# A change to a kernel

A Trainium2 kernel in raw Bass. Each change is traced through the code before it is run; then its result is given, and at the end why.

## The inputs

The reference program's inputs, by name, type and shape:

~~~text
L0_attn_hidden_states: float32 [1, 2048, 512]
L0_attn_q_w: float32 [512, 512]
L0_attn_q_b: float32 [512]
L0_attn_k_w: float32 [512, 512]
L0_attn_k_b: float32 [512]
L0_attn_v_w: float32 [512, 512]
L0_attn_v_b: float32 [512]
L0_attn_o_w: float32 [512, 512]
L0_attn_o_b: float32 [512]
L0_ffn_sw1: float32 [256, 512]
L0_ffn_swg: float32 [256, 512]
L0_ffn_sw2: float32 [512, 256]
L0_ffn_rw1: float32 [16, 256, 128]
L0_ffn_rwg: float32 [16, 256, 128]
L0_ffn_rw2: float32 [16, 128, 256]
L0_ffn_Wg: float32 [16, 512]
L0_ffn_Wdown: float32 [128, 512]
L0_ffn_Wup: float32 [512, 128]
L0_ffn_biases: float32 [16]
L1_attn_w_qkv: float32 [512, 1536]
L1_attn_w_out: float32 [512, 512]
L1_attn_q_gamma: float32 [32]
L1_attn_k_gamma: float32 [32]
L1_ffn_w_router: float32 [512]
L1_ffn_wq: float32 [512, 2048]
L1_ffn_bq: float32 [2048]
L1_ffn_wk: float32 [512, 1024]
L1_ffn_bk: float32 [1024]
L1_ffn_wv: float32 [512, 1024]
L1_ffn_bv: float32 [1024]
L1_ffn_wo: float32 [2048, 512]
L1_ffn_w_gate: float32 [512, 2048]
L1_ffn_w_up: float32 [512, 2048]
L1_ffn_w_down: float32 [2048, 512]
L1_ffn_ln1_w: float32 [512]
L1_ffn_ln2_w: float32 [512]
~~~

## The kernel

This version passes the check below. Parts that the changes do not touch are left out, as marked.

~~~python
from contextlib import ExitStack
import numpy as np
import concourse.bass as bass
from concourse import mybir
P = 128
F32 = mybir.dt.float32
F32R = mybir.dt.float32r
BF16 = mybir.dt.bfloat16
U32 = mybir.dt.uint32
I32 = mybir.dt.int32
ALU = mybir.AluOpType
ACT = mybir.ActivationFunctionType
AX = mybir.AxisListType.X
T = 2048
D = 512
NT = T // P
NC = D // P
TB = 512
NB = T // TB
BT = TB // P
BANK = 512
# ... lines 22 to 36 left out
        self.eng, self.sem, self.n = eng, sem, 0
# ... lines 38 to 42 left out
    last = None
# ... lines 44 to 47 left out
        last = pe.matmul(out, al, bh, start=False, stop=stop and end, **kw)
    return last
def mm32(pe, out, parts, start=True, stop=True, **kw):
    last = None
    for n, (a, b) in enumerate(parts):
        last = pe.matmul(out, a, b, start=start and n == 0, stop=stop and n == len(parts) - 1, **kw)
# ... lines 54 to 97 left out
    def __init__(self, G, M, tag, jobs, cols=1024, ring=2, stage=None, first=0, held=0):
        self.ring, self.first, self.held = ring, first, held
# ... lines 100 to 112 left out
    def load(self, queue, first=0, end=None):
# ... lines 114 to 136 left out
def stage_keys(nc, G, I, S, weights):
# ... lines 138 to 149 left out
    G.wt_out = G.sem("kv_wtout")
    RING = 4
# ... lines 152 to 156 left out
    with ExitStack() as stack:
# ... lines 158 to 169 left out
        def eT(b):
            return X[0:EXPERTS, b * BT, :]
        def wT(b):
            return X[0:EXPERTS, b * BT + 1, :]
# ... lines 174 to 200 left out
        def _(pe):
# ... lines 202 to 220 left out
            def values(t):
                if t >= 1:
                    pe.wait_ge(v_ready, t)
                mm3(pe, pss[V], [(x(t, c), w("v", c)) for c in range(NC)]).then_inc(v_mm, 1)
            def logits(b):
                if b >= 1:
                    pe.wait_ge(p1, b)
                pe.wait_ge(lo_ready, (b + 1) * BT)
# ... lines 229 to 231 left out
            def sums_of(t):
                pe.wait_ge(kp_ready, t + 1)
                pe.wait_ge(v_ready, t + 1)
                for g in range(NC):
                    last = pe.matmul(sum_of(g), kp[:, t % 2, g * P:(g + 1) * P], vv[:, t % 2, g, :],
                                     start=t == 0 and g in (0, NC - 1), stop=t == NT - 1, skip_group_check=True)
                last.then_inc(kv_done, 1)
# ... lines 239 to 243 left out
            for t in range(NT):
# ... lines 245 to 249 left out
                values(t)
                if t >= 1:
                    sums_of(t - 1)
# ... lines 253 to 259 left out
                if t == GATES:
                    pe.wait_ge(p1, NB)
                    for n in range(NT):
                        cols = slice((n % BT) * P, (n % BT + 1) * P)
                        last = pe.transpose(pss[SMALL][:, n * EXPERTS:(n + 1) * EXPERTS], eT(n // BT)[:, cols],
                                            G.ident[0:EXPERTS, 0:EXPERTS])
                    last.then_inc(ez_mm, 1)
                if TURNED <= t:
                    b = t - TURNED
                    if b < NB:
                        pe.wait_ge(gate_done, 1)
                        wait(pe, wt_sb, b)
                        for k in range(BT):
                            last = pe.transpose(pss[SMALL][0:EXPERTS, k * P:(k + 1) * P], gw[:, b * BT + k, :], G.ident[:, :])
                        last.then_inc(wt_mm, 1)
            sums_of(NT - 1)
# ... lines 276 to 339 left out
        def _(dve):
# ... lines 341 to 351 left out
            def scales(g):
# ... lines 353 to 355 left out
                dve.scalar_tensor_tensor(shift[:, cols], mv[:, cols, 0], -1.0, rstd[:, cols], ALU.mult, ALU.mult
# ... lines 357 to 361 left out
            def gates():
# ... lines 363 to 376 left out
                chain.done(dve.tensor_tensor(gw[:, :, :], gp[:, :, :], grep[:, :, :], ALU.mult))
                chain.done(dve.reduce_sum(gsum[:, :], gw[:, :, :], axis=AX))
                chain.done(dve.reciprocal(ginv[:, :], gsum[:, :]))
                chain.done(dve.tensor_scalar(ginv[:, :], ginv[:, :], ROUTE_SCALE, None, ALU.mult))
                dve.tensor_tensor(gz[:, :, :], gp[:, :, :], ginv[:, :].unsqueeze(2).to_broadcast([P, NT, EXPERTS]),
                                  ALU.mult).then_inc(share_ready, 1)
            def roots():
# ... lines 384 to 387 left out
                chain.done(dve.tensor_tensor(gbias[:, :, :], gbias[:, :, :], gz[:, :, :], ALU.mult))
                chain.done(dve.tensor_tensor(groot[:, :, :], groot[:, :, :], gbias[:, :, :], ALU.add))
                dve.scalar_tensor_tensor(gw[:, :, :], groot[:, :, :], 0.5, grep[:, :, :], ALU.mult, ALU.mult
# ... lines 391 to 430 left out
        G.sum_of = sum_of
# ... lines 432 to 439 left out
def stage_experts(nc, G, I, S):
# ... lines 441 to 444 left out
    sums = G.sem("ex_sums")
    U = 2 * NB
    W = 2 * HID + 2 * LAT
    RING = 4
    LATE = 3
    with ExitStack() as stack:
# ... lines 451 to 462 left out
        G.acc = acc
# ... lines 464 to 486 left out
        def _(pe):
# ... lines 488 to 496 left out
            def gates(i, k):
# ... lines 498 to 503 left out
                if isinstance(i, int) and i == 0 and k == 0:
                    pe.wait_ge(sums, 1)
# ... lines 506 to 588 left out
        def _(dve):
            for g in range(NC):
                dve.tensor_tensor(G.kvb[:, g, :], G.sum_of(g)[:, 0:P], G.headmask[:, :], ALU.mult)
            for g in range(NC):
                last = dve.tensor_tensor(G.ksb[:, g, :], G.headmask[:, 0:P:HD],
                                         G.sum_of(g)[:, P:P + 1].to_broadcast([P, P // HD]), ALU.mult)
            last.then_inc(sums, 1)
# ... lines 596 to 599 left out
            def weigh(i, k):
# ... lines 601 to 606 left out
                dve.scalar_tensor_tensor(rw[:, k % 2, :], gate[k % 2][:, :], 0.0, wb[:, par, b * TB:(b + 1) * TB],
                                         ALU.max, ALU.mult).then_inc(rw_done, 1)
            def hidden(i, k):
# ... lines 610 to 613 left out
                dve.tensor_tensor(h[:, k % RING, :], up[k % 2][:, :], tt[:, k % 2, :], ALU.mult).then_inc(h_done, 1)
# ... lines 615 to 622 left out
                        queries.low(dve, QUERIES_AT.index(k), QUERIES_AT.index(k) + 1)
            looped(dve, EXPERTS // 2, body)
def stage_attend0(nc, G, I):
    q_mm, e_done, r_done, qp_done, z_mm, zi_done, zs_mm, at_done, link, b_in = (
        G.sem("at_" + n) for n in ("q_mm", "e", "r", "qp", "z_mm", "zi", "zs_mm", "at", "link", "b_in"))
    n_done, nqb_done, sums_made, pair_done, second_done = (G.sem("at_" + n) for n in ("n", "nqb", "sums", "pair", "second"))
    turned, kv_hi, kv_lo, m_mm, m_hi, m_lo = (G.sem("at_" + n) for n in ("turned", "kv_hi", "kv_lo", "m_mm", "m_hi", "m_lo"))
    G.u_mm = G.sem("o0_u_mm")
    acc_hi, acc_lo = G.sem("at_acc_hi"), G.sem("at_acc_lo")
    with ExitStack() as stack:
        M = Memory(nc, stack, "at_")
        qh, ql = G.wqh, G.wql
        oh, ol = M.sb("oh", [P, NC * D], F32R), M.sb("ol", [P, NC * D], F32R)
# ... lines 636 to 642 stand in the diff
        kvTh, kvTl = M.sb("kvTh", [P, NC, P], F32R), M.sb("kvTl", [P, NC, P], F32R)
        pair32, pairsel = M.sb("pair32", [P, NC, P]), M.sb("pairsel", [P, NC, P], F32R)
        second4, second = M.sb("second4", [P, NC]), M.sb("second", [P, 1])
        ks64 = M.sb("ks64", [P, NC, 2 * HD])
        zi = M.sb("zi", [P, TB])
        zh, zz = M.sb("zh", [P, TB], F32R), M.sb("zz", [P, 2, TB], F32R)
        G.clear_semaphores()
        block = stack.enter_context(nc.Block())
        UN = NB * NC
        TURN = 7
        def chunk(c):
            return slice(c * D, (c + 1) * D)
        def spread_bank(n):
# ... lines 656 to 661 left out
        def _(pe):
# ... lines 663 to 673 left out
            def sums(b):
                wait(pe, zi_done, b - 1)
                if b == TURN - 6:
                    pe.wait_ge(kv_lo, 1)
                for g in range(NC):
                    n = b * NC + g
                    pe.wait_ge(qp_done, n + 1)
                    if n == 0:
                        pe.wait_ge(sums_made, 5)
                    last = pe.matmul(G.ps[6 + b % 2][(g % 2) * 2 * HD:(g % 2 + 1) * 2 * HD, :], ks64[:, g, :], G.X[:, n, :],
                                     start=g < 2, stop=g >= 2)
                last.then_inc(z_mm, 1)
# ... lines 686 to 697 left out
            def folded(g):
                if g == 0:
                    pe.wait_ge(acc_lo, NB)
                    weights.ready(pe, 0)
                    pe.wait_ge(kv_lo, 1)
                wait(pe, m_lo, g - 1)
                mm3(pe, G.ps[2 + g % 2][:, :], [((kvTh[:, g, :], kvTl[:, g, :]), (oh[:, chunk(g)], ol[:, chunk(g)]))]
                    ).then_inc(m_mm, 1)
            def spread(b, g):
                n = b * NC + g
                if b < NB - 1:
                    wait(pe, at_done, n - 1)
                elif g >= 2:
                    pe.wait_ge(at_done, n - 3)
                if n == 0:
                    pe.wait_ge(acc_lo, 2)
                    pe.wait_ge(pair_done, 4)
                if g == 0:
                    pe.wait_ge(zi_done, b + 1)
                pe.matmul(spread_bank(n), pairsel[:, g, :], zz[:, b % 2, :], start=True, stop=True).then_inc(zs_mm, 1)
            for g in range(NC):
                queries(0, g)
                if g == 1:
                    turns()
            for b in range(NB - 1):
                for g in range(NC):
                    queries(b + 1, g)
                    if b >= 1:
                        spread(b - 1, g)
                    if g == 0:
                        sums(b)
            folded(0)
            folded(1)
            spread(NB - 2, 0)
# ... lines 732 to 749 stand in the diff
                act.activation(G.acch[:, b * TB:(b + 1) * TB], G.acc[b][:, :], ACT.Copy).then_inc(acc_hi, 1)
            act.wait_ge(b_in, 16)
            act.mul(nqb[:, :], qb[:, :], -1.0).then_inc(nqb_done, 1)
            act.wait_ge(nqb_done, 1)
            def features(b):
                for g in range(NC):
                    n = b * NC + g
                    act.wait_ge(q_mm, n + 1)
                    wait(act, qp_done, n - 1)
                    act.activation(e[:, n % 2, :], G.ps[4 + n % 2][:, :], ACT.Relu, bias=nqb[:, g:g + 1],
                                   scale=-1.0).then_inc(n_done, 1)
                    act.wait_ge(n_done, n + 1)
                    act.activation(e[:, n % 2, :], e[:, n % 2, :], ACT.Exp, scale=-1.0).then_inc(e_done, 1)
# ... lines 763 to 766 left out
            for b in range(NB - 1):
                features(b + 1)
                weights.high(act, cuts[b], cuts[b + 1])
# ... lines 770 to 774 left out
        def _(pool):
# ... lines 776 to 778 left out
            sums = G.ksb[:, :, :].rearrange("p (a b) j -> p a b j", b=2)
            for a in range(2):
                for m in (0, HD // 2):
                    pool.tensor_copy(twos[:, a, :, m + 4 * a:m + 4 * a + 4], sums[:, a, :, :]).then_inc(sums_made, 1)
# ... lines 783 to 796 left out
        def _(dve):
# ... lines 798 to 807 left out
            def inverses(b):
                dve.wait_ge(z_mm, b + 1)
                wait(dve, zs_mm, (b - 1) * NC)
                chain.done(dve.tensor_scalar_add(zi[:, :], G.ps[6 + b % 2], RMS_EPS))
                chain.done(dve.reciprocal(zi[:, :], zi[:, :]))
                chain.done(dve.tensor_copy(zh[:, :], zi[:, :]))
                if b == 0:
                    dve.wait_ge(second_done, 3)
                    chain.done(dve.reduce_sum(second[:, :], second4[:, :], axis=AX))
                dve.scalar_tensor_tensor(zz[:, b % 2, :], raw(zh[:, :]), second[:, :], zi[:, :], ALU.mult, ALU.add
                                         ).then_inc(zi_done, 1)
            def weighed(b, g):
                n = b * NC + g
                dve.wait_ge(zs_mm, n + 1)
                dve.tensor_tensor(G.X[:, n, :], spread_bank(n), G.X[:, n, :], ALU.mult).then_inc(at_done, 1)
            def folded(g):
                dve.wait_ge(m_hi, g + 1)
                dve.tensor_tensor(ql[:, chunk(g)], G.ps[2 + g % 2][:, :], raw(qh[:, chunk(g)]), ALU.subtract).then_inc(m_lo, 1)
            for g in range(NC):
                feature(0, g)
            dve.wait_ge(kv_hi, 1)
            dve.tensor_tensor(kvTl[:, :, :], G.ps[TURN].rearrange("p (g n) -> p g n", g=NC), raw(kvTh[:, :, :]), ALU.subtract
# ... lines 830 to 850 stand in the diff
    names = ("r", "t", "h", "hh", "hl", "ath", "atl", "o_mm", "x1")
    r_done, t_done, h_done, hh_done, hl_done, ath_done, atl_done, o_mm, x1_done = (G.sem("o0_" + n) for n in names)
    u_mm = G.u_mm
    x_in = [G.sem(f"o0_x_in{n}") for n in range(2)]
    xb_done, b_in, q_mm, kh_done, kl_done = (G.sem("o0_" + n) for n in ("xb", "b_in", "q_mm", "kh", "kl"))
    k_in = [G.sem(f"o0_k_in{c}") for c in range(NC)]
    kp_high, kp_low = G.sem("o0_kp_high"), G.sem("o0_kp_low")
    POOLED = 2
    var_ready, sd_ready, rstd_ready, xn_ready, xt_ready, hi_ready, lo_ready, res_ready, link = (
        G.sem("b_" + n) for n in ("var", "sd", "rstd", "xn", "xt", "hi", "lo", "res", "link"))
    wr_in, sc_done, r_stored, plus_ready = (G.sem("b_" + n) for n in ("wr_in", "sc", "r_stored", "plus"))
    RING = 4
    xn_stored = [G.sem(f"b_xn_stored{n}") for n in range(RING)]
    with ExitStack() as stack:
# ... lines 865 to 881 left out
        xn, wr, weighed = M.sb("xn", [P, RING, D]), M.sb("wr", [P, D]), M.sb("weighed", [P, D], BF16)
# ... lines 883 to 947 left out
        def _(pool):
# ... lines 949 to 952 left out
            def table(n):
                k, m = n // 2, n % 2
                pool.wait_ge(G.tab_in, 48)
                pool.tensor_tensor(G.tab[:, k, m, :, :], cs[m][:, :, :],
                                   gam[:, k, m, :].unsqueeze(1).to_broadcast([P, NT, HD]), ALU.mult).then_inc(G.tables, 1)
# ... lines 958 to 973 left out
        def _(pe):
# ... lines 975 to 984 left out
            def output(t):
                b, k = t // BT, t % BT
# ... lines 987 to 1017 left out
            for b in range(NB):
# ... lines 1019 to 1022 left out
                for k in range(BT):
                    t = b * BT + k
# ... lines 1025 to 1032 left out
        def _(act):
# ... lines 1034 to 1039 left out
            def highs(n):
                b, half = n // 2, n % 2
                act.wait_ge(h_done, n + 1)
                wait(act, o_mm, (b - 1) * BT)
# ... lines 1044 to 1059 left out
            def residual(t):
                act.wait_ge(xn_ready, t + 1)
                act.wait_ge(plus_ready, t + 1)
                act.activation(G.X[:, t, :], G.X[:, t, :], ACT.Identity, bias=shift[:, t % 2:t % 2 + 1],
                               scale=plus[:, t % 2:t % 2 + 1]).then_inc(res_ready, 1)
# ... lines 1065 to 1082 left out
            for t in range(NT):
                b, k = t // BT, t % BT
# ... lines 1085 to 1097 left out
                residual(t)
# ... lines 1099 to 1102 left out
        def _(dve):
            chain = Chain(dve, link)
            def gated(n):
                dve.wait_ge(t_done, n + 1)
                dve.wait_ge(u_mm, 2 * n + 2)
                dve.tensor_tensor(r[n % 2], G.ps[gate_bank(n) + 1][:, :], r[n % 2], ALU.mult).then_inc(h_done, 1)
# ... lines 1109 to 1118 left out
            def total(t):
                dve.wait_ge(o_mm, t + 1)
                dve.wait_ge(xb_done, t + 1)
                dve.wait_ge(atl_done, (t // BT + 1) * NC)
# ... lines 1123 to 1129 left out
            def scales(t):
# ... lines 1131 to 1134 left out
                dve.scalar_tensor_tensor(shift[:, s], mv[:, 0:1], -1.0, rstd[:, s], ALU.mult, ALU.mult
# ... lines 1136 to 1147 left out
            def score(t):
# ... lines 1149 to 1152 left out
                dve.scalar_tensor_tensor(weighed[:, :], xn[:, t % RING, :], 1.0, wr[:, :], ALU.mult, ALU.mult,
# ... lines 1154 to 1164 left out
            for t in range(NT):
                b, k = t // BT, t % BT
# ... lines 1167 to 1187 left out
def stage_qkv(nc, G, I, S):
# ... lines 1189 to 1194 left out
    G.qk_out, G.v_out = qk_out, v_out
    with ExitStack() as stack:
# ... lines 1197 to 1218 left out
        G.last_heads, G.last_values = store_heads, last_values
# ... lines 1220 to 1222 left out
        def _(sp):
# ... lines 1224 to 1236 left out
            for t in range(NT):
# ... lines 1238 to 1243 left out
                if t == BT:
# ... lines 1245 to 1250 left out
                if t % BT == 1 and t > BT:
                    first_pair(t // BT - 1)
# ... lines 1253 to 1255 left out
        def _(pe):
# ... lines 1257 to 1279 left out
            def values(t):
                wait(pe, v_sb, t - 1)
                if t == 0:
                    for c in range(NC):
                        pe.wait_ge(vwl_done, c + 1)
                        last = mm3(pe, G.ps[4], [(x(0, c), (w["v"][0][:, c * D:(c + 1) * D], w["v"][1][:, c * D:(c + 1) * D]))],
                                   start=c == 0, stop=c == NC - 1)
                    last.then_inc(v_mm, 1)
                else:
                    product(t, "v", 4 + t % 2).then_inc(v_mm, 1)
# ... lines 1290 to 1292 left out
            values(0)
# ... lines 1294 to 1296 left out
            values(1)
            transposes(1)
            for t in range(3, NT):
# ... lines 1300 to 1302 left out
                if t >= 4:
                    values(t - 2)
            values(NT - 2)
            transposes(NT - 1)
            values(NT - 1)
# ... lines 1308 to 1368 left out
        def _(pool):
            pool.memset(vs[:, :, :, HD:2 * HD], 1.0).then_inc(ones_done, 1)
            for t in range(NT):
                pool.wait_ge(rs_done, t + 1)
                for k in range(2):
                    pool.wait_ge(sum_done, 2 * t + k + 1)
                    wait(pool, yt_mm, 2 * (t - 1) + k + 1)
                    pool.tensor_tensor(y[:, k, :].rearrange("p (h d) -> p h d", h=H0),
                                       t2[:, k, :].rearrange("p (h d) -> p h d", h=H0),
                                       rs[:, t % 2, k, :].unsqueeze(2).to_broadcast([P, H0, HD]), ALU.mult).then_inc(y_done, 1)
# ... lines 1379 to 1384 left out
        def _(dve):
# ... lines 1386 to 1391 left out
            def means(t):
# ... lines 1393 to 1395 left out
                dve.tensor_scalar(ms[:, :, :], ms[:, :, :], 1.0 / HD, RMS_EPS, ALU.mult, ALU.add).then_inc(ms_done, 1)
            def inverses(t):
                dve.wait_ge(sd_done, t + 1)
                wait(dve, y_done, 2 * (t - 1))
                dve.reciprocal(rs[:, t % 2, :, :], sd[:, :, :]).then_inc(rs_done, 1)
            def turned(t, k):
# ... lines 1402 to 1406 left out
                dve.tensor_tensor(t1[:, k, :].rearrange("p (h d) -> p h d", h=H0), q4,
                                  tab[:, k, 0, t, :].unsqueeze(1).to_broadcast([P, H0, HD]), ALU.mult)
                for m in range(2):
                    sin = tab[:, k, 1, t, m * half:(m + 1) * half].unsqueeze(1).to_broadcast([P, H0, half])
                    last = dve.tensor_tensor(r4[:, :, m * half:(m + 1) * half],
                                             q4[:, :, (1 - m) * half:(2 - m) * half], sin, ALU.mult)
# ... lines 1413 to 1426 left out
            inverses(0)
            turned(0, 1)
            for t in range(1, NT):
# ... lines 1430 to 1432 left out
                inverses(t)
                low(t - 1)
            low(NT - 1)
class Plan:
    def __init__(self, b):
        back = WINDOW // P
        q0, q1 = b * BT, (b + 1) * BT
# ... lines 1440 to 1442 left out
        for qt in range(q0, q1):
            first = max(0, qt - back)
            count = qt - first + 1
            pieces = max(-(-count // BT), 2 if count == BT else 1)
            cuts = [first + count * k // pieces for k in range(pieces + 1)]
            self.maxima.append((qt, list(zip(cuts, cuts[1:]))))
        self.chunks = 2 * sum(len(c) for _, c in self.maxima)
        self.back = back
def sums_of(dram, b0, b1):
    n = (b1 - b0) * H0 * TB // P
    return dram[b0:b1].rearrange("b h t -> (b h t)").rearrange("(p n) -> p n", n=n)
def spread_inverses(queue, S, b, z, sem):
    for j in range(P // HD):
        queue.dma_start(z[j * HD:(j + 1) * HD, :, :],
                        S.rden[b].rearrange("(g j) t -> j g t", j=P // HD)[j].partition_broadcast(HD)).then_inc(sem, 16)
def stage_attend1(nc, G, I, S):
    K3 = 3 * HD
    KM = K3 + 2
    plans = [Plan(b) for b in range(NB)]
    PAIRS = H0 // 2
    keys_before = [sum(len(p.keys) for p in plans[:b]) for b in range(NB)]
    KEYS = sum(len(p.keys) for p in plans)
    chunks_before = [sum(p.chunks for p in plans[:b]) for b in range(NB)]
    CHUNKS = sum(p.chunks for p in plans)
    scale = 1.0 / float(np.sqrt(HD))
    s_mm, p_done, av_mm, a_mm, a_red, m_done, mr_mm, mr_sb, o_sb, kones, link = (G.sem("l1_" + n) for n in (
        "s_mm", "p", "av_mm", "a_mm", "a_red", "m", "mr_mm", "mr_sb", "o_sb", "kones", "link"))
    q_in, k_in, v_in = ([G.sem(f"l1_{n}{k}") for k in range(2)] for n in ("q_in", "k_in", "v_in"))
# ... lines 1471 to 1476 stand in the diff
    nm_done, mh_done, cut_done = G.sem("l1_nm"), G.sem("l1_mh"), G.sem("l1_cut")
    sr_in, iota_done, se_link, sel_done, pos_mm, oh_done, pick_mm = (G.sem("se_" + n) for n in (
# ... lines 1479 to 1485 stand in the diff
        edges, cutoff, carry = M.sb("edges", [P, BANK + P]), G.stage, M.sb("carry", [P, 4, 1])
        mx, nm = M.sb("mx", [P, 2, BT, 3]), M.sb("nm", [P, 2, BT])
        mrow = M.sb("mrow", [P, BT, 2 * HD], F32R)
        M.sb("aligned", [P, 4])
        q, k = [G.q0, M.sb("q", [P, 2, T], F32R)], [G.k0, M.sb("k", [P, 2, T], F32R)]
        v0_at = nc.sbuf_base
        v = [M.sb(f"v{par}", [P, NT, 2, 2 * HD]) for par in range(2)]
        wraw = nc.alloc_sbuf_tensor_at("l1_wraw", [P, NC, D], F32, offset=v0_at)
        pt = nc.alloc_sbuf_tensor_at("l1_pt", [P, PR, 2, TB], F32, offset=G.qw_at)
        ob = M.sb("ob", [P, 2, TB])
        dn, dn2 = M.sb("dn", [P, 2 * H0 * TB // P]), M.sb("dn2", [P, H0 * TB // P])
        sr, junk, same = G.out_o1[:, :, :].rearrange("p g n -> p (g n)"), M.sb("junk", [P, 2, T], BF16), M.sb("same", [P, 2, P])
        count, rank_of, sel = M.sb("count", [P, NT, 6]), M.sb("rank", [P, NT]), M.sb("sel", [P, NT], BF16)
        place, numi, ordi = M.sb("place", [P, NT]), M.sb("numi", [P, NT], I32), M.sb("ordi", [P, SEL], I32)
        order, before = M.sb("order", [P, SEL]), M.sb("before", [P, P])
# ... lines 1501 to 1511 left out
        def _(sp):
# ... lines 1513 to 1524 left out
            def store(queue, unit_no, pair, b):
                queue.wait_ge(o_sb, unit_no + 1)
                for h in range(2):
                    rows = slice(h * 2 * HD, h * 2 * HD + HD)
                    queue.dma_start(S.o[bass.ds(pair * 2 * HD + h * HD, HD), b * TB:(b + 1) * TB], ob[rows, b % 2, :]
                                 ).then_inc(o_out[b % 2], 16)
                    one = slice(h * 2 * HD + HD, h * 2 * HD + HD + 1)
                    queue.dma_start(S.den[b, bass.ds(pair * 2 + h, 1), :], ob[one, b % 2, :]
                                 ).then_inc(o_out[b % 2], 16)
# ... lines 1534 to 1547 left out
            def body(i, first, last):
                for u in range(2 * NB):
                    par, b, _, _, no = unit(i, u)
                    if last and u == NB + 1:
                        sp.wait_ge(o_out[0], 64 * (PAIRS * NB // 2 - 1))
                        sp.wait_ge(av_mm, (PAIRS - 1) * KEYS)
                        sp.dma_start(G.out_o[:, :, :], S.o[:, 0:TB].rearrange("(g p) t -> p g t", p=P)).then_inc(out_o_in, 16)
                    if last and u == NB + 2:
                        sp.wait_ge(o_out[1], 64 * (PAIRS * NB // 2 - 1))
                        sp.dma_start(dn[:, :], sums_of(S.den, 0, 2)).then_inc(den_in, 16)
                        sp.wait_ge(rden, 1)
                        sp.dma_start(sums_of(S.rden, 0, 2), dn[:, :]).then_inc(rden_out, 16)
                        sp.wait_ge(rden_out, 16)
                        spread_inverses(sp, S, 0, G.out_z, z_in)
                        sp.wait_ge(sel_done, 1)
                        sp.dma_start(G.out_o1[:, :, :], S.o[:, TB:2 * TB].rearrange("(g p) t -> p g t", p=P)).then_inc(out_o1_in, 16)
                    if last and u == NB + 3:
                        sp.wait_ge(o_out[0], 64 * (PAIRS * NB // 2))
# ... lines 1566 to 1571 stand in the diff
                        store(sp, no, i * 2 + par, b)
                    if last and u == NB - 1:
                        sp.wait_ge(av_mm, (PAIRS - 1) * KEYS)
                        sp.dma_start(wraw[:, :, :], I["w_out"].rearrange("(c p) n -> p c n", p=P)).then_inc(w_in, 16)
                    if b == NB - 1 and not last:
                        load(i * 2 + 2 + par, par, False)
            looped(sp, PAIRS // 2, body)
            G.o_out = [(o_out[n], 64 * PAIRS * NB // 2) for n in range(2)]
            sp.wait_ge(out_o_in, 16)
            sp.wait_ge(out_o1_in, 16)
            sp.wait_ge(rden2_out, 16)
        assert KEYS % 2 == 0
        def position(u, j):
            return (u // NB) * KEYS + keys_before[u % NB] + j
# ... lines 1586 to 1599 left out
        for u in range(2 * NB):
            chunks = [(u, "chunk", h, m, c, k0, k1) for h in range(2)
                      for m, (qt, cuts) in enumerate(plans[u % NB].maxima) for c, (k0, k1) in enumerate(cuts)]
# ... lines 1603 to 1631 left out
        def _(pe):
            def maximum(i, n):
# ... lines 1634 to 1639 left out
                if kind == "chunk":
# ... lines 1641 to 1648 left out
                    qt = b * BT + m
# ... lines 1650 to 1652 left out
                else:
                    pe.wait_ge(m_done, no + 1)
                    for m in range(BT):
# ... lines 1656 to 1674 left out
            def places():
                pe.wait_ge(sel_done, 1)
                pe.wait_ge(a_red, PAIRS * CHUNKS)
                pe.wait_ge(mr_sb, PAIRS * NB * 2)
                pe.matmul(G.ps[6][:, 0:NT], G.strict[:, :], sel[:, :], start=True, stop=False, skip_group_check=True)
                for t in range(NT - 1):
                    last = pe.matmul(G.ps[6][:, t + 1:NT], onesb[:, :], sel[:, t:t + 1].to_broadcast([P, NT - 1 - t]),
                                     start=False, stop=t == NT - 2, skip_group_check=True)
                last.then_inc(pos_mm, 1)
# ... lines 1684 to 1690 left out
            def values(i, u, j):
                par, b, keys, _, no = unit(i, u)
                kt, qa, qz = plans[b].keys[j]
                n = keys + j
                if cut(b, j) is None:
                    pe.wait_ge(p_done, n + 1)
                else:
                    pe.wait_ge(cut_done, cuts_upto(i, u, j))
                if j == 0:
                    wait(pe, o_sb, no)
                    if b == 0:
                        pe.wait_ge(v_in[par], (i + 1) * 16)
                bank = G.ps[4]
                for h in range(2):
                    last = pe.matmul(bank[h * 2 * HD:(h + 1) * 2 * HD, (qa - b * BT) * P:(qz + 1 - b * BT) * P],
                                     v[par][:, kt, h, :], pt[:, step_part(b, j), h, 0:(qz - qa + 1) * P],
                                     start=j == 0, stop=j == len(plans[b].keys) - 1)
                last.then_inc(av_mm, 1)
# ... lines 1709 to 1712 left out
            def body(i, first, last):
                for u in range(2 * NB):
# ... lines 1715 to 1717 left out
                    for j in range(0, steps, 2):
# ... lines 1719 to 1722 left out
                        if end and j == PLACES:
                            places()
                        if end and j == PICKS:
# ... lines 1726 to 1733 left out
                        values(i, u, j)
                        values(i, u, j + 1)
            looped(pe, PAIRS // 2, body)
        @block.gpsimd
        def _(pool):
# ... lines 1739 to 1748 left out
            def masked(i, u, j):
# ... lines 1750 to 1755 left out
                pool.tensor_tensor(turn[:, :], before[:, 0:2], before[:, 0:2], ALU.mult)
# ... lines 1757 to 1769 left out
        def _(act):
# ... lines 1771 to 1783 left out
            def output(i, u):
                par, b, keys, _, no = unit(i, u)
                act.wait_ge(av_mm, keys + len(plans[b].keys))
                if i_at_least(i, u, 2):
                    act.wait_ge(o_out[b % 2], (i * 4 + (u // 2)) * 64)
# ... lines 1789 to 1801 left out
            def body(i, first, last):
                for u in range(2 * NB):
                    for j in range(0, len(plans[u % NB].keys), 2):
# ... lines 1805 to 1812 left out
                        if last and u == 2 * NB - 1 and j in (6, 8):
                            for g in range(j - 6, j - 4):
                                act.wait_ge(on, g + 1)
# ... lines 1816 to 1826 left out
        def _(dve):
# ... lines 1828 to 1833 left out
            def reduce(i, n):
# ... lines 1835 to 1838 left out
                qt = b * BT + m
# ... lines 1840 to 1864 left out
            def segments(t):
                cuts = sorted({*range(0, T + 1, BANK), t * P})
                return list(zip(cuts, cuts[1:]))
            def rank(t, n):
                own, pieces = G.score[:, t:t + 1], segments(t)
                if t == 0 and n == 0:
                    dve.memset(count[:, :, :], 0.0)
# ... lines 1872 to 1877 left out
                if n < len(pieces):
                    k0, k1 = pieces[n]
                    dve.tensor_scalar(junk[:, t % 2, k0:k1], sr[:, k0:k1], own, 0.0, ALU.is_ge if k1 <= t * P else ALU.is_gt,
                                      ALU.add, accum_out=count[:, t, n:n + 1])
                    return
                tokens.done(dve.scalar_tensor_tensor(same[:, t % 2, :], sr[:, t * P:(t + 1) * P], own, before[:, :],
                                                     ALU.is_equal, ALU.mult, accum_out=count[:, t, n:n + 1]))
                if t == NT - 1:
                    tokens.done(dve.reduce_sum(rank_of[:, :], count[:, :, :], axis=AX))
# ... lines 1887 to 1893 left out
            def places():
                dve.wait_ge(pos_mm, 1)
                tokens.done(dve.scalar_tensor_tensor(place[:, :], G.ps[6][:, 0:NT], 1.0, sel[:, :], ALU.add, ALU.mult))
            def onehots(tiles):
                for t in tiles:
                    dve.tensor_scalar(onehot[:, t, :], order[:, :], place[:, t:t + 1], None, ALU.is_equal
                                      ).then_inc(oh_done, 1)
            def chosen():
                dve.wait_ge(pick_mm, 1)
                tokens.done(dve.tensor_copy(picked[:, :, :], G.ps[7][:, 0:2 * NS].rearrange("p (m n) -> p m n", n=2)))
                tokens.done(dve.scalar_tensor_tensor(G.idx[:, :], picked[:, :, 0], float(P), picked[:, :, 1],
                                                     ALU.mult, ALU.add))
            for at in due(0, -1, False):
                if at[1] == MB:
                    chain.done(dve.tensor_copy(mrow[:, :, :].rearrange("p m n -> p (m n)"), edges[:, P:P + BT * 2 * HD]))
                reduce(*at)
            def body(i, first, last):
                for u in range(2 * NB):
                    for j in range(len(plans[u % NB].keys)):
                        for at in due(i, position(u, j), last) if j % 2 else ():
                            reduce(*at)
                        if first:
                            ranked(position(u, j), range(0, NT // 2), 8, 2 * KEYS - 8)
                        if last:
                            ranked(position(u, j), range(NT // 2, NT), 2, 2 * KEYS - 16)
                        if last and u == 2 * NB - 2 and j % 2 == 0 and j // 2 < NC:
                            c = j // 2
                            part = slice(c * D, (c + 1) * D)
                            dve.wait_ge(w_hi, c // 2 + 1)
                            dve.tensor_tensor(G.out_wl[:, part], wraw[:, c, :], raw(G.out_wh[:, part]), ALU.subtract
                                              ).then_inc(w_lo, 1)
                    if last and u == 2 * NB - 2:
# ... lines 1926 to 1945 stand in the diff
    ROWS = 4
    def __init__(self, G, M):
        self.xs = M.sb("xs", [P, NS, D])
        self.cs = [M.sb("routed_cos", [P, NS, HDF]), M.sb("routed_sin", [P, NS, HDF])]
        self.hn = M.sb("hn", [P, NS, D])
        self.hT_at = G.nc.sbuf_base
        self.hT = M.sb("hT", [P, NC, SEL])
        self.rows_at = G.nc.sbuf_base
        self.rows = M.sb("rows", [P, self.ROWS, D])
        self.bias_at = G.nc.sbuf_base
        self.bias = M.sb("bias", [P, (NHQ + 2 * NHK) * HDF])
        self.ring, self.ring32 = G.ring, G.ring32
        self.ln, self.sc = M.sb("ln", [P, 2, NC]), M.sb("sc", [P, NS])
# ... lines 1959 to 1966 left out
    def normalise(self, dve, chain, x, k):
        dve.tensor_tensor(self.hn[:, :, :], x, x, ALU.mult).then_inc(self.sq_done, 1)
        dve.wait_ge(self.sq_done, k + 1)
        chain.done(dve.reduce_sum(self.ms[:, :], self.hn[:, :, :], axis=AX))
        dve.tensor_scalar(self.ms[:, :], self.ms[:, :], 1.0 / D, RMS_EPS, ALU.mult, ALU.add).then_inc(self.ms_done, 1)
        dve.wait_ge(self.sd_done, k + 1)
        chain.done(dve.reciprocal(self.rs[:, :], self.sd[:, :]))
        for m in range(NS):
            dve.tensor_scalar(self.hn[:, m, :], x[:, m, :], self.rs[:, m:m + 1], None, ALU.mult).then_inc(self.hn_done, 1)
# ... lines 1976 to 1978 left out
    def transposed(self, pe, G, k):
        for m in range(NS):
            pe.wait_ge(self.hn_done, k * NS + m + 1)
            for c in range(NC):
                last = pe.transpose(G.ps[6 + m][:, c * P:(c + 1) * P], self.hn[:, m, c * P:(c + 1) * P], G.ident[:, :])
            last.then_inc(self.hT_mm, 1)
    def weigh(self, dve, G, k):
        dve.wait_ge(self.ln_in, 32)
        for m in range(NS):
            dve.wait_ge(self.hT_mm, k * NS + m + 1)
            dve.tensor_tensor(self.hT[:, :, m * P:(m + 1) * P], G.ps[6 + m].rearrange("p (c n) -> p c n", c=NC),
                              self.ln[:, k, :].unsqueeze(2).to_broadcast([P, NC, P]), ALU.mult).then_inc(self.hT_done, 1)
def stage_output1(nc, G, I, S, R, out):
# ... lines 1992 to 1998 stand in the diff
    with ExitStack() as stack:
        M = Memory(nc, stack, "o1_")
        dn = M.sb("dn", [P, H0 * TB // P])
        o_at = nc.sbuf_base
        o = [None, G.out_o1] + [M.sb(f"o{b}", [P, NC, TB]) for b in range(2, NB)]
        z = M.sb("z", [P, 2, NC, TB])
        half = NC * TB * 4
        oh = [G.out_oh] + [nc.alloc_sbuf_tensor_at(f"o1_oh{b}", [P, NC, TB], F32R, offset=G.qw_at + (b % 2) * half)
                           for b in range(1, NB)]
        ol = [G.out_ol, nc.alloc_sbuf_tensor_at("o1_ol1", [P, NC, TB], F32R, offset=G.out_o1_at)]
        ol += [nc.alloc_sbuf_tensor_at(f"o1_ol{b}", [P, NC, TB], F32R, offset=o_at + (b - 2) * half)
               for b in range(2, NB)]
        r = R.rows
        block = stack.enter_context(nc.Block())
        @block.sync
        def _(sp):
# ... lines 2015 to 2048 stand in the diff
        def _(pool):
            for m in range(NS):
                where = bass.IndirectOffsetOnAxis(G.idx[:, m:m + 1], 0)
                pool.indirect_dma_start(R.xs[:, m, :], None, S.xn, where).then_inc(gath, 16)
# ... lines 2053 to 2058 stand in the diff
            G.last_outputs(act)
            def high(b, g):
                act.wait_ge(on, (b - 1) * NC + g + 1)
                if b >= 3:
                    act.wait_ge(o_mm, (b - 1) * BT)
                act.activation(oh[b][:, g, :], o[b][:, g, :], ACT.Copy).then_inc(ohi, 1)
            for t in range(NT):
                b, k = t // BT, t % BT
                if b + 1 < NB:
                    high(b + 1, k)
                elif k == 0:
                    R.root(act, 0)
                act.wait_ge(res, t + 1)
                act.dma_start(out[t * P:(t + 1) * P, :], r[:, t % R.ROWS, :]).then_inc(stored[t % R.ROWS], 16)
        @block.vector
        def _(dve):
            chain = Chain(dve, link)
            def normal(b, g):
# ... lines 2077 to 2084 stand in the diff
            for t in range(NT):
                b, k = t // BT, t % BT
                if t == BT - 1:
                    dve.wait_ge(den_in, 16)
                    dve.reciprocal(dn[:, :], dn[:, :]).then_inc(rden, 1)
                if b + 1 < NB:
                    normal(b + 1, k)
                elif k == 0:
                    dve.wait_ge(gath, 16 * 4 * NS)
                    R.normalise(dve, chain, R.xs[:, :, :], 0)
                elif k == BT - 1:
                    R.weigh(dve, G, 0)
                dve.wait_ge(o_mm, t + 1)
                dve.wait_ge(r_in[t % R.ROWS], 16 * (t // R.ROWS + 1))
                dve.tensor_tensor(r[:, t % R.ROWS, :], G.ps[t % BANKS], r[:, t % R.ROWS, :], ALU.add).then_inc(res, 1)
# ... lines 2100 to 2102 left out
        def _(pe):
            for t in range(NT):
                b, k = t // BT, t % BT
# ... lines 2106 to 2117 left out
    cut = lambda a, n: WA[:, NC * a:NC * (a + n)].rearrange("p (c n) -> p c n", c=NC)
# ... lines 2119 to 2126 left out
def stage_routed(nc, G, I, R, out):
# ... lines 2128 to 2148 left out
    with ExitStack() as stack:
# ... lines 2150 to 2222 left out
        def _(pool):
# ... lines 2224 to 2243 left out
            for k in range(R.ROWS):
                pool.wait_ge(R.out_stored[k], 16 * NT // R.ROWS)
# ... lines 2246 to 2263 left out
        def _(pe):
# ... lines 2265 to 2270 left out
            def values(n):
                u, m = vunits[n]
                rows = slice(m * P, (m + 1) * P)
                wait(pe, v_done, n - 1)
                if n == 0:
                    pe.wait_ge(hTl_done, NS)
                for c in range(NC):
                    if m == 0:
                        pe.wait_ge(vwl_done, u * NC + c + 1)
                    _, hi, low = value_piece(u * NC + c)
                    last = mm3(pe, G.ps[4 + n % 2], [((hTh[:, c, rows], hTl[:, c, rows]), (hi, low))], start=c == 0, stop=c == NC - 1)
                last.then_inc(v_mm, 1)
# ... lines 2283 to 2288 left out
            for n in range(NH):
                if n == VALUES_AT:
                    for i in range(len(vunits)):
                        values(i)
# ... lines 2293 to 2307 left out
            def spread(h):
                pe.wait_ge(pn_done, h + 1)
                wait(pe, pt_done, h - 1)
                for j in range(3):
                    last = pe.transpose(G.ps[2 + h % 2][:, j * P:(j + 1) * P], pr[:, h % 3, j * P:(j + 1) * P], G.ident[:, :])
                last.then_inc(pt_mm, 1)
# ... lines 2314 to 2324 left out
            for h in range(NHQ):
                if h + 2 < NHQ:
                    scores(h + 2)
                spread(h)
# ... lines 2329 to 2388 left out
        def _(act):
# ... lines 2390 to 2400 left out
            for p in range(2 * NC):
                if p == NC:
                    for k in range(R.ROWS):
                        act.wait_ge(R.out_stored[k], 16 * NT // R.ROWS)
# ... lines 2405 to 2420 left out
            def spread(h):
                act.wait_ge(pt_mm, h + 1)
                wait(act, av_mm, h - 1)
                act.activation(pt[:, h % 2, :], G.ps[2 + h % 2][:, 0:3 * P], ACT.Copy).then_inc(pt_done, 1)
# ... lines 2425 to 2432 left out
            for h in range(NHQ):
                spread(h)
# ... lines 2435 to 2496 left out
        def _(dve):
            chain = Chain(dve, link)
            def turned(n):
# ... lines 2500 to 2503 left out
                dve.scalar_tensor_tensor(t1[:, n % 3, :], part, R.hb[:, n:n + 1], cosT[:, :], ALU.add, ALU.mult)
                for k in range(2):
                    rows = slice((1 - k) * P // 2, (2 - k) * P // 2)
                    last = dve.scalar_tensor_tensor(dst[k * P // 2:(k + 1) * P // 2, :], part[rows, :], R.hb[rows, n:n + 1],
                                                    sinT[rows, :], ALU.add, ALU.mult)
# ... lines 2509 to 2529 left out
            def maxima(h):
# ... lines 2531 to 2537 left out
                dve.tensor_scalar(nm[:, h % 3, :], nm[:, h % 3, :], scale, None, ALU.mult).then_inc(nm_done, NS)
            def normalised(h):
                dve.wait_ge(p_done, NS * (h + 1))
                chain.done(dve.reciprocal(rsum[:, h % 3, :], ssum[:, h % 3, :]))
                for m in range(NS):
                    cols = slice(m * P, (2 * m + 1) * P)
                    last = dve.tensor_scalar(pr[:, h % 3, cols], pr[:, h % 3, cols], rsum[:, h % 3, m:m + 1], None, ALU.mult)
# ... lines 2545 to 2548 left out
            def gate_up_low(fb, n):
                whole, hi, low, ln = gu_piece(fb, n)
                dve.wait_ge(guh_done, fb * 2 * NC + n + 1)
                dve.scalar_tensor_tensor(low, whole, ln, raw(hi), ALU.mult, ALU.subtract).then_inc(gul_done, 1)
# ... lines 2553 to 2572 left out
            dve.tensor_scalar(R.ms[:, :], R.ms[:, :], 1.0 / D, RMS_EPS, ALU.mult, ALU.add).then_inc(R.ms_done, 1)
# ... lines 2574 to 2576 left out
            def product(j):
                m = j % NS
                dve.wait_ge(sig_done, j + 1)
                dve.scalar_tensor_tensor(sig[:, j % 2, :], G.ps[2 * (j % 3)], R.rs[:, m:m + 1], sig[:, j % 2, :], ALU.mult, ALU.mult
# ... lines 2581 to 2584 left out
                dve.scalar_tensor_tensor(mt[:, j % 2, :], G.ps[2 * (j % 3) + 1], R.rs[:, m:m + 1], sig[:, j % 2, :], ALU.mult, ALU.mult
# ... lines 2586 to 2606 left out
            for m in range(NS):
                dve.wait_ge(dn_mm, m + 1)
                chain.done(dve.tensor_tensor(hn[:, m, :], G.ps[4 + m], x1[:, m, :], ALU.add))
                dve.tensor_scalar(hn[:, m, :], hn[:, m, :], gate[:, m:m + 1], None, ALU.mult).then_inc(delta_done, 1)
class Scratch:
    def __init__(self, nc):
# ... lines 2613 to 2620 left out
        self.den = dram("layer1_sums", [NB, H0, TB])
        self.score = dram("layer1_scores", [T])
        self.rden = dram("layer1_inverse_sums", [NB, H0, TB])
# ... lines 2624 to 2639 left out
    def sem(self, name):
        self.sems.append(self.nc.alloc_semaphore(name=name))
        return self.sems[-1]
# ... lines 2643 to 2649 left out
def program(nc, I, out):
    S = Scratch(nc)
    with ExitStack() as stack:
        G = Globals(nc, stack)
# ... lines 2654 to 2705 left out
        with ExitStack() as routed:
# ... lines 2707 to 2715 left out
            G.out_z = nc.alloc_sbuf_tensor_at("out_z", [P, NC, TB], F32, offset=k0_at + half)
# ... lines 2717 to 2769 left out
def kernel(**inputs):
# ... lines 2771 to 2775 left out
    dram = {name: nc.dram_tensor(name + "_in", a.shape, mybir.dt.from_np(a.dtype), kind="ExternalInput").ap()
# ... lines 2777 to 2782 left out
~~~

## The check

Each version is built for the chip and then run in the instruction-level simulator with its race detector on. The run must end, and the outputs must be finite and agree with the reference within bounds. A version can fail by a data race, a semaphore race, a deadlock, NaN or inf, wrong values, a read of memory that it has not written, or a refusal by the build. The simulator fills memory that was never written with NaN and refuses most reads of bytes that still belong to an earlier tile.

## Change 1, to the kernel above

~~~diff
--- before.py
+++ after.py
@@ -636,7 +636,7 @@
         weights = SplitWeights(G, M, "o0s_", [
             (h[:, :], l[:, :], I[n + "T"].rearrange("(c p) n -> p c n", p=P))
             for n, (h, l) in (("o", (oh, ol)), ("sw1", G.sw["sw1"]), ("swg", G.sw["swg"]))], cols=D, ring=NC, stage=G.stage)
-        cuts = [0, 3, 6, 8]
+        cuts = [0, 4, 8, 8]
         assert cuts[-1] == len(weights.pieces)
         qb, nqb = M.sb("qb", [P, NC]), M.sb("nqb", [P, NC])
         e, r = M.sb("e", [P, 2, TB]), M.sb("r", [P, 2, TB])
@@ -732,18 +732,16 @@
             spread(NB - 2, 1)
             weights.ready(pe, 2)
             shared_part(0, "swg")
-            sums(NB - 1)
+            folded(2)
+            folded(3)
             spread(NB - 2, 2)
             spread(NB - 2, 3)
-            folded(2)
-            folded(3)
+            sums(NB - 1)
             shared_part(0, "sw1")
             shared_part(1, "swg")
-            spread(NB - 1, 0)
-            spread(NB - 1, 1)
+            for g in range(NC):
+                spread(NB - 1, g)
             shared_part(1, "sw1")
-            spread(NB - 1, 2)
-            spread(NB - 1, 3)
         @block.scalar
         def _(act):
             for b in range(NB):
@@ -830,21 +828,23 @@
                               ).then_inc(kv_lo, 1)
             for b in range(NB - 1):
                 for g in range(NC):
+                    if b == NB - 2 and g == NC - 1:
+                        weighed(b - 1, g)
                     feature(b + 1, g)
-                    if b >= 1:
+                    if b >= 1 and not (b == NB - 2 and g == NC - 1):
                         weighed(b - 1, g)
                     if g == 0:
                         inverses(b)
                 weights.low(dve, cuts[b], cuts[b + 1])
+            folded(0)
+            folded(1)
             weighed(NB - 2, 0)
             weighed(NB - 2, 1)
-            folded(0)
-            folded(1)
-            inverses(NB - 1)
             folded(2)
             folded(3)
             weighed(NB - 2, 2)
             weighed(NB - 2, 3)
+            inverses(NB - 1)
             for g in range(NC):
                 weighed(NB - 1, g)
 def stage_output0(nc, G, I, S):
@@ -1471,6 +1471,7 @@
     o_out = [G.sem(f"l1_o_out{k}") for k in range(2)]
     den_in, rden, rden_out, z_in, out_o_in, out_o1_in = (
         G.sem("l1_" + n) for n in ("den_in", "rden", "rden_out", "z_in", "out_o_in", "out_o1_in"))
+    G.z1_in = G.sem("l1_z1_in")
     den2_in, rden2, rden2_out = (G.sem("l1_" + n) for n in ("den2_in", "rden2", "rden2_out"))
     w_in, w_hi, w_lo, on, ohi = (G.sem("l1_" + n) for n in ("w_in", "w_hi", "w_lo", "on", "ohi"))
     first_in, far_ones = G.sem("l1_first_in"), G.sem("l1_far_ones")
@@ -1479,7 +1480,7 @@
         "sr_in", "iota", "link", "sel", "pos_mm", "oh", "pick_mm"))
     PR = 4
     LEAD = 37
-    PLACES, PICKS = 4, 10
+    PLACES, PICKS = 0, 8
     MB = 3
     with ExitStack() as stack:
         M = Memory(nc, stack, "l1_")
@@ -1566,6 +1567,8 @@
                         sp.dma_start(dn2[:, :], sums_of(S.den, 2, 3)).then_inc(den2_in, 16)
                         sp.wait_ge(rden2, 1)
                         sp.dma_start(sums_of(S.rden, 2, 3), dn2[:, :]).then_inc(rden2_out, 16)
+                        sp.wait_ge(on, NC)
+                        spread_inverses(sp, S, 1, G.out_z, G.z1_in)
                     if last and u == 2 * NB - 1:
                         G.last_outputs = lambda queue, no=no, pair=i * 2 + par, b=b: store(queue, no, pair, b)
                     else:
@@ -1926,20 +1929,17 @@
                         dve.wait_ge(den_in, 16)
                         dve.reciprocal(dn[:, :], dn[:, :]).then_inc(rden, 1)
                     if last and u == 2 * NB - 1:
+                        places()
+                        onehots(range(NT))
                         dve.wait_ge(z_in, 64)
                         dve.wait_ge(out_o_in, 16)
                         for g in range(NC):
                             dve.tensor_tensor(G.out_o[:, g, :], G.out_z[:, g, :], G.out_o[:, g, :], ALU.mult).then_inc(on, 1)
-                        places()
-                        onehots(range(NT // 4))
                         dve.wait_ge(den2_in, 16)
                         dve.reciprocal(dn2[:, :], dn2[:, :]).then_inc(rden2, 1)
-                        onehots(range(NT // 4, NT // 2))
                         for g in range(NC):
                             dve.wait_ge(ohi, g + 1)
                             dve.tensor_tensor(G.out_ol[:, g, :], G.out_o[:, g, :], raw(G.out_oh[:, g, :]), ALU.subtract)
-                            if g % 2 == 1:
-                                onehots(range((g + 3) * NT // 8, (g + 5) * NT // 8))
                         chosen()
             looped(dve, PAIRS // 2, body)
 class Routed:
@@ -1992,7 +1992,8 @@
     ohi, olo, on, o_mm, res, link = (G.sem("o1_" + n) for n in ("hi", "lo", "on", "mm", "res", "link"))
     den_in, rden, rden_out, gath = (G.sem("o1_" + n) for n in ("den_in", "rden", "rden_out", "gath"))
     r_in, stored = ([G.sem(f"o1_{n}{k}") for k in range(R.ROWS)] for n in ("r_in", "stored"))
-    o_in, z_in = ([G.sem(f"o1_{n}{b}") for b in range(1, NB)] for n in ("o_in", "z_in"))
+    o_in = [G.sem(f"o1_o_in{b}") for b in range(1, NB)]
+    z_in = [None, G.z1_in, G.sem("o1_z_in2"), G.sem("o1_z_in3")]
     R.out_stored = stored
     wh, wl = G.out_wh, G.out_wl
     BANKS = 6
@@ -2015,34 +2016,20 @@
             def values(b):
                 cols = slice(b * TB, (b + 1) * TB)
                 sp.dma_start(o[b][:, :, :], S.o[:, cols].rearrange("(g p) t -> p g t", p=P)).then_inc(o_in[b - 1], 16)
-            def inverses(b):
-                if b == 3:
-                    sp.wait_ge(on, NC)
-                spread_inverses(sp, S, b, z[:, b % 2, :, :], z_in[b - 1])
             def residual(t):
                 if t >= R.ROWS:
                     sp.wait_ge(stored[t % R.ROWS], 16 * (t // R.ROWS))
                 sp.dma_start(r[:, t % R.ROWS, :], S.r[t * P:(t + 1) * P, :]).then_inc(r_in[t % R.ROWS], 16)
-            inverses(1)
             residual(0)
             residual(1)
             values(2)
-            for sem, count in G.o_out:
-                sp.wait_ge(sem, count)
-            sp.dma_start(dn[:, :], sums_of(S.den, NB - 1, NB)).then_inc(den_in, 16)
+            spread_inverses(sp, S, 2, z[:, 0, :, :], z_in[2])
             residual(2)
             residual(3)
-            inverses(2)
+            values(3)
             sp.dma_start(R.ln[:, 0, :], I["ln1_w"]).then_inc(R.ln_in, 16)
             sp.dma_start(R.ln[:, 1, :], I["ln2_w"]).then_inc(R.ln_in, 16)
-            sp.wait_ge(rden, 1)
-            sp.dma_start(sums_of(S.rden, NB - 1, NB), dn[:, :]).then_inc(rden_out, 16)
-            for t in range(BT, BT + 2):
-                residual(t)
-            values(3)
-            sp.wait_ge(rden_out, 16)
-            inverses(3)
-            for t in range(BT + 2, NT):
+            for t in range(BT, NT):
                 residual(t)
             R.load_biases(sp, I)
         @block.gpsimd
@@ -2053,6 +2040,13 @@
                 for n, name in enumerate(("cos128", "sin128")):
                     pool.indirect_dma_start(R.cs[n][:, m, :], None, I[name], where).then_inc(gath, 16)
                 pool.indirect_dma_start(R.sc[:, m:m + 1], None, S.score.unsqueeze(1), where).then_inc(gath, 16)
+            for sem, count in G.o_out:
+                pool.wait_ge(sem, count)
+            pool.dma_start(dn[:, :], sums_of(S.den, NB - 1, NB)).then_inc(den_in, 16)
+            pool.wait_ge(rden, 1)
+            pool.dma_start(sums_of(S.rden, NB - 1, NB), dn[:, :]).then_inc(rden_out, 16)
+            pool.wait_ge(rden_out, 16)
+            spread_inverses(pool, S, 3, z[:, 1, :, :], z_in[3])
             pool.wait_ge(gath, 16 * 4 * NS)
         @block.scalar
         def _(act):
@@ -2077,8 +2071,9 @@
                 if g == 0:
                     if b >= 2:
                         dve.wait_ge(o_in[b - 1], 16)
-                    dve.wait_ge(z_in[b - 1], 64)
-                dve.tensor_tensor(o[b][:, g, :], z[:, b % 2, g, :], o[b][:, g, :], ALU.mult).then_inc(on, 1)
+                    dve.wait_ge(z_in[b], 64)
+                inverse = G.out_z if b == 1 else z[:, b % 2, :, :]
+                dve.tensor_tensor(o[b][:, g, :], inverse[:, g, :], o[b][:, g, :], ALU.mult).then_inc(on, 1)
             def low(b, g):
                 dve.wait_ge(ohi, (b - 1) * NC + g + 1)
                 dve.tensor_tensor(ol[b][:, g, :], o[b][:, g, :], raw(oh[b][:, g, :]), ALU.subtract).then_inc(olo, 1)
~~~

### Trace

1. Hunks in order.
   - attend0 `cuts`: `[0, 3, 6, 8]` becomes `[0, 4, 8, 8]`, moving split-weight pieces among block iterations.
   - attend0 TensorE tail: reorders `folded(2)`, `folded(3)`, `spread(2,2..3)`, `sums(3)`, `spread(3,*)`; banks 2, 3, 7 and the spread banks.
   - attend0 VectorE: swaps `weighed(1,3)` with `feature(3,3)`; tail reordered; `m_lo`, `at_done`, `zi_done`.
   - attend1: new semaphore `G.z1_in`; `PLACES, PICKS` go from 4, 10 to 0, 8.
   - attend1 sync: after the `rden2_out` DMA, waits `on` and loads block 1's inverses into `G.out_z`.
   - attend1 VectorE: `places()` and all `onehots` now precede the `on` products.
   - output1 semaphores: `z_in` becomes `[None, G.z1_in, z_in2, z_in3]`.
   - output1 sync: `inverses` removed, `values(3)` moved up, and the `G.o_out` waits with the `den`/`rden` chain removed.
   - output1 GpSimd: receives those waits, that chain and the block 3 spread into `z[:, 1]`.
   - output1 `normal`: block 1 reads `G.out_z`, the others `z[:, b % 2]`.

2. `cuts`: ScalarE runs `features(b + 1)` then `weights.high(act, cuts[b], cuts[b + 1])`; VectorE runs `weights.low` over the same ranges. The trips are 0..4, 4..8 and empty. With `ring=NC` = 4, pieces 4..7 reuse slots 0..3, whose last use is `low(0..4)` at b = 0, ahead of the `low(4..8)` at b = 1. ScalarE's highs therefore wait only on earlier lows and loads. The load body is left out. The assert on `cuts[-1]` still sees 8. No cycle appears.

3. VectorE swap at b = 2, g = 3: could `weighed(1, 3)` block on something that needs `feature(3, 3)`? It waits `zs_mm` >= 8, from `spread(1, 3)`, which follows `queries(3, 3)` (n = 15). The body of `queries` is left out, but `feature(3, 2)` has already brought `qp_done` to 15, and ScalarE's `wait(act, qp_done, n - 1)` needs 14. `spread(1, 3)` itself waits `at_done` >= 6, met by `weighed(1, 1)`. No cycle through the printed waits.

4. attend0 tail, by counts:
   - TensorE `folded(2)` waits `m_lo` >= 1 and `folded(3)` waits `m_lo` >= 2; VectorE now runs `folded(0)` and `folded(1)` first.
   - `spread(2,2)` (n = 10) waits `at_done` >= 9 and `spread(2,3)` waits 10; `weighed(2,0)` and `weighed(2,1)` give 9 and 10 before VectorE's `folded(2)`.
   - `sums(3)` waits `zi_done` >= 2. `inverses(3)` waits `z_mm` >= 4 and `zs_mm` >= 8; both arrive without any later VectorE work.
   - `spread(3,0)` waits `zi_done` >= 4; `spread(3,2)` and `spread(3,3)` wait `at_done` 11 and 12, which VectorE reached before `inverses(3)`.
   `zz[:, 1]` was last read by `spread(1,*)`, covered by the `zs_mm` wait. `shared_part` and the body of `spread_bank` are left out. The shared parts issued ahead of `spread(3,0)` are the same set as before, and VectorE's reads of banks 2 and 3 now precede `zi_done` = 4.

5. `PLACES = 0`: TensorE waits `sel_done` 1, all `a_red` and all `mr_sb` at the start of the last unit. Is any maximum issued after that point? The schedule around `LEAD` is left out; unit 7's maxima feed its own scores, so a placement after its first scores is not suggested by the printed code. `sel` comes out of `ranked`, whose last range is bounded by `2 * KEYS - 16`, while VectorE's `due` and `ranked` work precedes its final block. Nothing printed makes `sel` wait on TensorE work past that point. Bank 6's earlier readers are covered by the two count waits.

6. `PICKS = 8`: the body is left out but presumably needs the one-hots. VectorE now does `places()` (needs `pos_mm` from j = 0) and `onehots(range(NT))` before waiting for `z_in`, `out_o_in`, `den2_in` or `ohi`. The one-hots therefore depend on neither ScalarE's j = 6 and 8 steps nor the stores. ScalarE's `act.wait_ge(on, g + 1)` is met by VectorE once `z_in` reaches 64, which comes from sync at u = 6. `chosen()` remains last. No deadlock.

7. New spread into `G.out_z`: the old contents are read by the four `on` products; `sp.wait_ge(on, NC)` needs 4, so all four reads are over. The source `S.rden[1]` belongs to `sums_of(S.rden, 0, 2)`, whose `rden_out` 16 sync awaited at u = 6. Four DMAs of 16 give the 64 that `normal(1)` awaits. The handle outlives the stage as `G.o_out` does: the printed head of stage_output1 has no `clear_semaphores`. Whether another output1 tile lies over `out_z` depends on lines left out.

8. GpSimd chain in output1: it waits both `G.o_out` counts (64 * 8 * 4 / 2 = 1024 each), loads `dn`, and waits `rden`, which VectorE raises at t = 3 after `den_in`. It then stores, waits `rden_out` 16 and spreads block 3 into `z[:, 1]`. No earlier use of `z[:, 1]` remains. `S.rden[2]` for sync's spread into `z[:, 0]` is covered by `sp.wait_ge(rden2_out, 16)` at the end of attend1. These reads are ordered.

9. The removed sync block also carried a wait for `S.o`. `values(3)` is `sp.dma_start(o[b][:, :, :], S.o[:, cols]...)` with columns 1536 to 2047, all 512 rows. Who writes them? Unit 7 has b = 3, and at `last and u == 2 * NB - 1` sync does not store it. `G.last_outputs` is bound instead and runs as `G.last_outputs(act)` in output1's ScalarE block. It issues `queue.dma_start(S.o[...], ob[rows, b % 2, :])`, raising `o_out[1]` by 16 per DMA. Those rows are the last head pair's 64 rows of `S.o`, inside what `values(3)` reads.

10. What orders that store before the load? Sync's new sequence is `residual(0)`, `residual(1)`, `values(2)`, `spread_inverses(... 2 ...)`, `residual(2)`, `residual(3)`, `values(3)`.
    - `residual` waits only for `t >= R.ROWS` = 4, so none of these four waits.
    - Sync's last waits in attend1 are `out_o_in`, `out_o1_in` and `rden2_out`; none reaches `o_out[1]` = 1024. Its earlier `o_out[1]` wait was 64 * 15 = 960, short by exactly the last unit.
    - A barrier between the stages cannot help, since the store is issued inside output1.
    - The `G.o_out` waits now run on GpSimd's queue, and no semaphore leads from there to sync before `values(3)`.
    The Trainium skill's DMA page says DMAs from different issuing engines share the engines and are not ordered; only the completion semaphore orders dependent transfers. The read of `S.o` is unordered with its write. `values(2)` is safe: `o_out[0]` >= 64 * 16 was awaited in attend1 at u = 7.

11. Weighing: steps 2 to 8 show no failure in the printed lines. Steps 9 and 10 show a DRAM read and write with no ordering on any schedule. Stale or NaN values in `o[3]` could follow, but with the race detector on, the unordered pair is the first thing met. The forecast is a data race on `S.o` between sync's `values(3)` and ScalarE's last output stores.

Verdict before the run: it fails with a data race (chance of passing: 4 in 100).

### Result

The version failed with a data race.

~~~text
RaceCondition: Single-core race (core 0)
WRITE(o1_z) without proper synchronization with prior op READ(l1_ob) that updates l1_o_out1 to 976, but this WRITE only waited on l1_o_out1 >= 960 since its last clear or decrement (4 increments before that are not counted). Both are SDMA packets (numbered per (queue, engine) ring, over the whole run, in the order their producers registered them): prior is packets on HWDGE queue of Activation (qActDynamicHW) engines 0,1,2,3,4,5,6,7,8,9,10,11,12,13,14,15 (#4 on engine 0); current is packets on HWDGE queue of SP (qSPDynamicHW) engines 0,1,2,3,4,5,6,7,8,9,10,11,12,13,14,15 (#425 on engine 0): dif [cut]
Prior Instruction I-14590 : ACT DMACopy wait:S[l1_o_sb]>=32 out=[dt.float32@layer1_o_set+919040:[[2048, 32], [1, 512]]] in=[dt.float32@l1_ob_set+512:[[1024, 32], [1, 512]]] queue=qActDynamicHW mode=Copy oob_is_err=True cce_op=AluOpType.bypass single_packet=False ant_dge_precooked=True  update:S[l1_o_out1]+=16
Current Instruction I-14515 :  SP DMACopy out=[dt.float32@o1_z_set:[[4096, 32], [512, 4], [1, 512]]] in=[dt.float32@layer1_inverse_sums_set+16384:[[0, 32], [2048, 4], [1, 512]]] queue=qSPDynamicHW mode=Copy oob_is_err=True cce_op=AluOpType.bypass single_packet=False ant_dge_precooked=True  update:S[o1_z_in2]+=16
~~~

## Trying a fix

The message sets sync's block 2 spread into `z[:, 0]` (`o1_z`) against ScalarE's read of `ob[rows, 1, :]` (`l1_ob`). Its output offset 919040 = 448 * 2048 + 1536 marks pair 7, head 0, block 3. That first of four last DMAs raises `l1_o_out1` from 960 to 976; sync had waited only for 64 * 15 = 960. `z` likely lies over `ob`. The change moved the `G.o_out` waits to GpSimd, so neither this spread nor `values(3)`, whose `S.o` source step 10 found unordered, follows the stores. The text is cut after `dif`. Sync must again await both `G.o_out` counts. Ahead of the spread, one pair of waits covers both accesses; ahead of `values(3)` it would miss the spread. GpSimd's waits stay for its own chain.

~~~diff
--- before.py
+++ after.py
@@ -2024,4 +2024,6 @@
             residual(1)
             values(2)
+            for sem, count in G.o_out:
+                sp.wait_ge(sem, count)
             spread_inverses(sp, S, 2, z[:, 0, :, :], z_in[2])
             residual(2)
~~~

Count 1024 includes all four last stores, so their reads of `ob` and writes of `S.o` end before the spread and `values(3)`. `G.last_outputs(act)` opens ScalarE's block and needs nothing from sync in output1, so no cycle arises. The remaining risk is an overlap hidden until now: a left-out allocation over `G.out_z`, which now lives into output1, or over what GpSimd's chain writes. The printed counts otherwise hold. Chance of passing: 83 in 100.

The patched version passed the check.

The patched version passed; it was not run on a chip. The patch cures the fault. "Sync must again await both `G.o_out` counts" is too strong: sync had awaited `o_out[0]` >= 1024 at u = 7, so only `o_out[1]` adds order. `residual(2)` and `residual(3)` stand behind the waits, as they did before the change. The reported pair shows that `z` and `ob` share bytes, which the try called only likely; the lines that fix both addresses are partly left out. No run tested the `values(3)` ordering alone.

## Why change 1 failed

The deciding rule is in the message, and the DMA page of the Trainium skill agrees: DMAs issued from sync and from ScalarE are not ordered with each other, and what orders them is a wait on the full completion count, on the later DMA's queue or on a queue from which a semaphore leads to it. Before the change, both `G.o_out` waits stood on sync ahead of `inverses(2)`, which wrote the same half `z[:, 0]`, and ahead of `values(3)`. A chip could store inverses instead of outputs (not run).

The trace in hindsight. Step 10 decided it: sync holds only 960 of 1024 and nothing leads from GpSimd to sync before `values(3)`. The missing wait is the reported cause, but the pair differs.

Step 11 is false in "the unordered pair is the first thing met" on `S.o`: the report names `o1_z` against `l1_ob`, and `spread_inverses` for block 2 precedes `values(3)` on sync. Step 8 closed "These reads are ordered" for `S.rden` but never asked whose bytes `z[:, 0]` overwrites.

The `S.o` race follows from the code but was not reported; the patched version orders it. Steps 2 to 7 lean partly on left-out lines, and step 5 partly on a guess; the pass of the patched version, which keeps those edits, settles their doubts for the simulator.

To carry over. When a completion wait moves to another queue, list every later access that relied on it, on the old queue or through a semaphore from there, and check its destination as well as its source against what a still pending transfer reads or writes, reused buffers included.
